# A change to a kernel

A Trainium2 kernel in raw Bass. Each change is traced through the code before it is run; then its result is given, and at the end why.

## The inputs

From the reference program:

~~~python
kernel_name = 'mk_early_fusion_d1_tok_img1024_r4_7d7561'
~~~

The reference program's inputs, by name, type and shape:

~~~text
x: float32 [32, 3, 224, 224]
txt: float32 [32, 128, 256]
L0_tok_W_embed: float32 [768, 256]
L0_tok_b_embed: float32 [256]
L0_tok_pos_embed: float32 [1, 196, 256]
L0_attn_Wq: float32 [8, 32, 32]
L0_attn_Wk: float32 [8, 32, 32]
L0_attn_Wv: float32 [8, 32, 32]
L0_attn_W1: float32 [256, 256]
L0_attn_W2: float32 [256, 256]
L0_attn_gn_w: float32 [256]
L0_attn_gn_b: float32 [256]
L0_ffn_gate_w: float32 [8, 256]
L0_ffn_w1: float32 [8, 256, 1024]
L0_ffn_w2: float32 [8, 1024, 256]
~~~

## The kernel

This version passes the check below. Parts that the changes do not touch are left out, as marked.

~~~python
from contextlib import ExitStack
import concourse.bass as bass
from concourse import mybir
F32 = mybir.dt.float32
F16 = mybir.dt.float16
U32 = mybir.dt.uint32
I32 = mybir.dt.int32
ALU = mybir.AluOpType
ACT = mybir.ActivationFunctionType
AX = mybir.AxisListType
RADD_MAX = bass.bass_isa.ReduceOp.max
P = 128
B = 32
SIDE, PATCH = 14, 16
CIN = 3
WPIX = SIDE * PATCH
NPATCH = SIDE * SIDE
NTXT = 128
S = NPATCH + NTXT
D = 256
DH = D // P
HEADS, HD = 8, 32
HPH = P // HD
HP = NPATCH // 2
CH = ((0, HP), (HP, HP), (NPATCH, NTXT))
NE, FF = 8, 1024
FO = FF // P
CAP = 2 * S // NE
PAD = CAP + 1
SIZES = (3, 4, 4, 4, 4, 4, 4, 3, 2)
NG = len(SIZES)
G = max(SIZES)
FIRST = tuple(sum(SIZES[:g]) for g in range(NG + 1))
GROUP = tuple((g, s) for g in range(NG) for s in range(SIZES[g]))
NX = NG * NE
SL = G * CAP
NC = -(-SL // P)
ROWS = NE * G
ROUNDS = (CAP + 7) // 8
NSENT = ROUNDS * 8 - CAP
RW = S + NSENT
EPS = 1e-5
GUESS = float(0x5F3759DF - 0x00400000 - 0x40000000)
JH = PATCH // 2
CI = CIN * PATCH
ES = CIN * PATCH * PATCH // P
EX = 2 * CI
LEFT = ES
XS = 2048.0
WH = DH * FF
WP = 2 * WH
NA = 3
AQ, AW = 0, 1
RQ, RV, RK, RG = 0, 1, 2, 3
NR = 5
PASSES = ((0, 0), (1, 0), (0, 1))
NH = 3
C_DQ = 0
C_MASK = C_DQ + DH * S
C_KD = C_MASK + HEADS * P
C_FULL = C_KD + HEADS
C_BD = C_FULL + DH
C_ID = C_BD + P
C_ROW = C_ID + P
ROW_SIZES = tuple(sorted(set(SIZES)))
C_ALL = C_ROW + len(ROW_SIZES)
NSMALL = DH * NE + 2 * DH
C_IDX = 3 * P
GAP = {1: 1, 2: 5, 3: 3, 4: 4, 5: 3, 6: 5, 7: 4, 8: 3, 9: 5, 10: 3, 11: 1, 12: 2}
WARM = {1: 3, 2: 10, 3: 4, 4: 7, 6: 7, 7: 5, 8: 3, 10: 9, 12: 3}
GAP_ROUTE = 6
GAP_ROUND = 4
GAP_REST = 8
MIX = ((0, 2, 0, 0, D + NE), (1, 2, D + NE, 0, P), (1, 3, D + NE, P, D + NE), (2, 3, 0, 0, D + NE))
COST = {"gather": 0.648, "mm1": 6 * 0.324, "mm2": 12 * 0.324, "back": 1.3}
def chunks(g):
    n = SIZES[g] * CAP
    return tuple((k0, min(P, n - k0)) for k0 in range(0, n, P))
def group_of(e):
    return e // NE
def on_vector(e):
    return (1, 3) if group_of(e) >= NG - 2 else (3,)
def vector_pairs(e):
    return sum(len(on_vector(k)) for k in range(e))
def fetched(e):
    return 16 * sum(SIZES[group_of(k)] for k in range(e % 2, e + 1, 2))
def pieces(e):
    return sum(len(chunks(group_of(k))) for k in range(e))
def images_before(n, half):
    return (n - half + 1) // 2
QUICK = {"mask": 3, 8: 1, 10: 2, 2: 1, "post": 1, "norm2": 1, 4: ROUNDS}
CALM = ({"mask": 3, 8: 1, 1: 1, 2: 1, "post": 1, 4: 1}, {"mask": ROUNDS})
def calm(g):
    return 0 < g and g + 1 < NG
def rounds_behind(i, where, left):
    if i < FIRST[1]:
        return None, 0
    g, s = GROUP[i][0] - 1, GROUP[i][1]
    if calm(g):
        n = CALM[s].get(where, 0) if s < 2 else 0
    else:
        n = QUICK.get(where, 0) if s == 0 else 0
    return g, min(n, left.get(g, ROUNDS))
def attention_steps():
    left, front = {}, []
    def put(gap, step, i=None, where=None):
        front.append((gap, step))
        if where is not None:
            choose(i, where)
    def choose(i, where):
        g, n = rounds_behind(i, where, left)
        for _ in range(n):
            left[g] = left.get(g, ROUNDS) - 1
            front.append((0, ("choose", g, ROUNDS - 1 - left[g])))
            if not left[g]:
                front.append((0, ("topk", g)))
    put(0, ("attn", 0, 0))
    put(0, ("norm1", 0))
    for p in (1, 2, 3, 4):
        put(GAP[p], ("attn", 0, p))
    for i in range(B):
        g, s = GROUP[i]
        more = i + 1 < B
        for p in (5, 6, 7):
            put(GAP[p], ("attn", i, p))
        if g and s == 0:
            put(0, ("turnp", g - 1))
            put(0, ("choose", g - 1, -1))
        choose(i, "mask")
        put(GAP[8], ("attn", i, 8), i, 8)
        if more:
            put(0, ("attn", i + 1, 0))
        if s == 1 and calm(g - 1):
            put(0, ("index", g - 1))
        put(GAP[9], ("attn", i, 9))
        if more:
            put(0, ("norm1", i + 1))
        put(GAP[10], ("attn", i, 10), i, 10)
        if more:
            put(GAP[1], ("attn", i + 1, 1), i, 1)
            put(GAP[2], ("attn", i + 1, 2), i, 2)
        put(0, ("post", i), i, "post")
        if more:
            put(GAP[3], ("attn", i + 1, 3))
        put(0, ("norm2", i), i, "norm2")
        if more:
            put(GAP[4], ("attn", i + 1, 4), i, 4)
        elif g:
            choose(i, 4)
        put(GAP[11], ("attn", i, 11))
        if g and s == 0 and not calm(g - 1):
            put(0, ("index", g - 1))
        put(GAP[12], ("attn", i, 12))
        if i + 1 == FIRST[g + 1]:
            put(GAP_ROUTE if g + 1 == NG else 0, ("soft", g))
    g = NG - 1
    put(GAP_ROUTE, ("turnp", g))
    put(0, ("choose", g, -1))
    for r in range(ROUNDS):
        put(GAP_ROUND, ("choose", g, r))
    put(0, ("topk", g))
    put(0, ("index", g))
    put(GAP_REST, ("rest",))
    return front
def expert_steps():
    def begin(e):
        return [("mm1", e, 0), ("mm1", e, 1)] + ([("gather", e + 1, hf) for hf in range(DH)] if (e + 1) % NE else [])
    parts, steps = [], [("gather", 0, hf) for hf in range(DH)] + begin(0)
    for e in range(NX):
        steps += [("mm1", e, 2), ("mm1", e, 3)] + ([("back", e - 1)] if e else [])
        steps += [("mm1", e, f) for f in range(4, FO)]
        halves = [[("mm2", e, dh, half) for dh in range(DH)] for half in range(2)]
        if (e + 1) % NE:
            steps += begin(e + 1) + halves[0] + halves[1]
        elif e + 1 < NX:
            parts.append(steps)
            steps = [("gather", e + 1, hf) for hf in range(DH)] + halves[0] + begin(e + 1) + halves[1]
        else:
            steps += halves[0] + halves[1] + [("back", e)]
    return parts + [steps]
def prepare_steps():
    at = {}
    def put(key, kind, n, k=None, *parts):
        for a in parts or (None,):
            at.setdefault(key, []).append((kind, n) if k is None else (kind, n, k, a))
    put(("attn", 0, 6), "reduce", 0, 0, 0, 1)
    put(("attn", 0, 6), "reduce", 0, 1, 0, 1)
    put(("attn", 0, 9), "scales", 0)
    put(("norm1", 1), "reduce", 1, 0, 0, 1)
    put(("attn", 1, 4), "hi", 0, 0, 0, 1)
    put(("attn", 1, 5), "hi", 0, 1, 0, 1)
    put(("attn", 1, 6), "lo", 0, 0, 0, 1)
    put(("attn", 1, 6), "reduce", 1, 1, 0, 1)
    put(("norm1", 2), "scales", 1)
    put(("norm1", 2), "lo", 0, 1, 0, 1)
    put(("attn", 2, 4), "hi", 1, 0, 0, 1)
    put(("attn", 2, 5), "hi", 1, 1, 0, 1)
    put(("attn", 2, 6), "lo", 1, 0, 0, 1)
    put(("norm1", 3), "lo", 1, 1, 0, 1)
    put(("attn", 3, 6), "reduce", 2, 0, 0, 1)
    put(("attn", 3, 6), "reduce", 2, 1, 0, 1)
    for n in range(2, NE):
        e = n - 1
        if n > 2:
            put(("mm2", e - 2, 1, 0), "reduce", n, 0, 0)
            put(("mm2", e - 2, 1, 1), "reduce", n, 0, 1)
            put(("mm1", e - 1, 4), "reduce", n, 1, 0)
            put(("mm1", e - 1, 6), "reduce", n, 1, 1)
        put(("mm1", e, 1), "scales", n)
        put(("mm2", e - 1, 0, 0), "hi", n, 0, 0)
        put(("mm2", e - 1, 0, 1), "hi", n, 0, 1)
        put(("mm1", e, 2), "lo", n, 0, 0)
        put(("mm1", e, 2), "hi", n, 1, 0)
        put(("mm1", e, 3), "lo", n, 0, 1)
        put(("mm1", e, 4), "hi", n, 1, 1)
        put(("mm1", e, 5), "lo", n, 1, 0)
        put(("mm1", e, 7), "lo", n, 1, 1)
    return at
def opens(step):
    if step[0] != "attn" or GROUP[step[1]][0] == 0 or GROUP[step[1]][1] != 1:
        return step[0] == "rest"
    return step[2] == (12 if calm(GROUP[step[1]][0] - 1) else 7)
def with_exponentials(steps):
    merged, owed, ready = [], None, False
    for step in steps:
        if owed is not None and step == ("turnp", owed):
            merged += ([("prob", owed)] if ready else [("exp", owed), ("prob", owed)])
            owed, ready = None, False
        merged.append(step)
        if step[0] == "soft" and 2 <= step[1]:
            owed, ready = step[1], False
        elif step[0] == "soft":
            merged += [("exp", step[1]), ("prob", step[1])]
        elif owed is not None and not ready and step[0] == "mm1" and step[2] == (3 if owed == NG - 2 else 1):
            merged.append(("exp", owed))
            ready = True
        elif owed is not None and ready and step[0] == "attn":
            merged.append(("prob", owed))
            owed, ready = None, False
    return merged
def plan():
    front, parts, at = attention_steps(), expert_steps(), prepare_steps()
    steps, back, share, done, spent = [], [], 0.0, 0.0, 0.0
    def put(step):
        steps.append(step)
        steps.extend(at.get(step, []))
    for k, (gap, step) in enumerate(front):
        done += gap
        while back and spent + COST[back[0][0]] / 2 <= share * done:
            spent += COST[back[0][0]]
            put(back.pop(0))
        put(step)
        if opens(step):
            for left in back:
                put(left)
            back, ahead = parts.pop(0), front[k + 1:]
            stop = next((n + 1 for n, (_, later) in enumerate(ahead) if opens(later)), len(ahead))
            done, spent = 0.0, 0.0
            share = sum(COST[b[0]] for b in back) / max(1.0, sum(gap for gap, _ in ahead[:stop]))
    for left in back:
        put(left)
    return with_exponentials(steps)
def build(nc, x, txt, We, be, pos, Wq, Wk, Wv, W1, W2, gnw, gnb, gate, w1, w2, const, out):
    ctx = ExitStack()
    with ctx:
        def sb(name, shape, dt=F32):
            return ctx.enter_context(nc.sbuf_tensor(name, shape, dt))
        sems = []
        def sem(name):
            h = ctx.enter_context(nc.semaphore(name))
            sems.append(h)
            return h
        wscr = nc.dram_tensor("w_split", (NE, 2, P, WP), F16, kind="Internal").ap()
        scr_x = [nc.dram_tensor(f"x_split{k}", (G * S, 2 * D), F16, kind="Internal").ap() for k in range(3)]
        scr_slot = nc.dram_tensor("choice_slot", (ROWS * CAP, 2), F32, kind="Internal").ap()
        out_rows = out.rearrange("b s d -> (b s) d")
        cst = sb("cst", [P, C_ALL])
        dq = cst[:, C_DQ:C_MASK].rearrange("p (h s) -> p h s", h=DH)
        mask = cst[:, C_MASK:C_KD].rearrange("p (h n) -> p h n", h=HEADS)
        kd = cst[:, C_KD:C_FULL]
        full = cst[:, C_FULL:C_BD]
        bd = cst[:, C_BD:C_ID]
        ident = cst[:, C_ID:C_ROW]
        ident16 = sb("ident16", [P, P], F16)
        we = sb("we", [P, ES, D])
        posb = sb("posb", [P, 2, D])
        aw = sb("aw", [P, 2, NA, DH, P], F16)
        vsum = sb("vsum", [P, DH])
        wv = sb("wv", [P, DH, P])
        w2g = sb("w2g", [P, DH, D + NE])
        undo = sb("undo", [P, 4])
        gn = sb("gn", [P, 2, DH])
        gateT = sb("gateT", [P, DH, NE])
# ... lines 294 to 341 left out
        val = sb("val", [ROWS, 2, RW])
        top = sb("top", [ROWS, ROUNDS * 8])
        topi = sb("topi", [ROWS, ROUNDS * 8], U32)
        pack = sb("pack", [ROWS, CAP, 2])
        xhl = sb("xhl", [P, 2, 3, 2, D], F16)
# ... lines 347 to 358 left out
        def half_of(n, k):
            return raw[(2 * n + k) % 4]
        def hidden(e):
            n = SIZES[group_of(e)] * CAP
            return h1[:, e % 2, :, :, :].rearrange("p k f n -> p (k f n)")[:, 0:2 * FO * n]\
                .rearrange("p (k f n) -> p k f n", k=2, f=FO)
        def split_half(n, k, part):
            return wr[:, n % 2, k, part, :].rearrange("p (a b) -> p a b", a=2)
# ... lines 367 to 377 left out
        pa = ctx.enter_context(nc.psum_tensor("pa", [P, 4, 512], F32))
        pf = ctx.enter_context(nc.psum_tensor("pf", [P, 4, 512], F32))
        turned = pf[:, 0:2, 0:G * PAD].bitcast(F16).rearrange("p b (k s n) -> p b k s n", k=2, s=G)
        def taken(e, hf):
            n = SIZES[group_of(e)]
            return xin[:, e % 2, hf, :, 0:n * CAP].rearrange("p k (s n) -> p k s n", s=n)
# ... lines 384 to 397 left out
        mm = [sem("mm_" + n) for n in names]
        (M_EMB, M_XT, M_Q, M_G, M_ST, M_SA, M_SB, M_RET, M_ROW, M_RT, M_W2, M_NEAR) = mm
        m_wT, c_wT, m_fold = sem("mm_wT"), sem("c_wT"), sem("mm_fold")
        c_gate, m_w2T, c_w2T, m_w2G, c_w2G = (sem(n) for n in ("c_gate", "mm_w2T", "c_w2T", "mm_w2gate", "c_w2gate"))
        c_h, c_st, c_mv, c_rs, c_xh = (sem("c_" + n) for n in ("h", "st", "mv", "rs", "xh"))
        c_xThi, c_xT, c_q, c_k, c_rT, c_kt, c_th, c_s2, c_s2b, c_state = (
            sem("c_" + n) for n in ("xT_hi", "xT", "q", "k", "rT", "kt", "th", "s2", "s2b", "state"))
        c_scA, c_scB, c_sq, c_ss, c_rg, c_rn, c_oT, c_h2 = (
            sem("c_" + n) for n in ("scA", "scB", "sq", "ss", "rg", "rn", "oT", "h2"))
        c_st2, c_mv2, c_rs2, c_nb2, c_xs, c_hi, c_lo, c_std, c_near, c_far, c_lg = (
            sem("c_" + n) for n in ("st2", "mv2", "rs2", "nb2", "xs", "hi", "lo", "std", "near", "far", "lg"))
        c_soft, c_exp, c_prob, m_pT, c_val, c_top, c_pick, m_iT, c_idx = (
            sem("c_" + n) for n in ("soft", "exp", "prob", "pT", "val", "top", "pick", "iT", "idx"))
        m_g, c_g, c_slout, c_gs = sem("mm_gather"), sem("c_gather"), sem("c_slout"), sem("c_gs")
# ... lines 412 to 417 left out
        def patches(t, j, c):
            rows = SIDE // 2
            return t[:, rows * c:rows * (c + 1), :].rearrange("p a (b j) -> p a b j", j=PATCH)[:, :, :, j]
        n_x = 16 * 2 * (CIN + 2)
        def gains(e):
            return e + 1 if e < NE else NE + group_of(e)
        steps = plan()
        with nc.Block(no_gpsimd_drain=True) as block:
            @block.sync
            def _(sp):
                def load_image(i):
                    def rows(c, shift):
                        return x[i, c].rearrange("(a i) w -> i a w", i=PATCH)[:, :, shift:WPIX]
                    for half in range(2):
                        for c in range(CIN):
                            q = CI * half + PATCH * c
                            sp.dma_start(xt[q:q + PATCH, :, 0:WPIX - JH * half], rows(c, JH * half)).then_inc(d_x, 16)
                        q = EX + PATCH * half
                        sp.dma_start(xt[q:q + PATCH, :, :], rows(half, 0)).then_inc(d_x, 16)
                        sp.dma_start(xe[q:q + PATCH, :, 0:WPIX - JH * half], rows(2, JH * half)).then_inc(d_x, 16)
                def load_text(i):
                    sp.dma_start(h[:, i % 2, 2, :], txt[i]).then_inc(d_h[i % 2], 16)
                def load_raw(n, k):
                    dst = half_of(n, k)
                    for a in range(2):
                        if k == 0:
                            sp.dma_start(dst[:, a, :], w1[n, P * a:P * (a + 1), :]).then_inc(d_raw[(2 * n + k) % 4], 16)
                        else:
                            sp.dma_start(dst[:, a, :].rearrange("p (o d) -> p o d", d=D),
                                         w2[n, FF // 2 * a:FF // 2 * (a + 1), :].rearrange("(o p) d -> p o d", p=P))\
                                .then_inc(d_raw[(2 * n + k) % 4], 16)
# ... lines 449 to 472 left out
                for step in steps:
# ... lines 474 to 483 left out
                    elif step[0] == "attn" and step[2] == 11:
                        i = step[1]
                        g, s = GROUP[i]
                        sp.wait_ge(c_hi, i + 1)
                        sp.wait_ge(c_lo, i + 1)
# ... lines 489 to 495 left out
                        sp.dma_start(rows[NPATCH:S],
                                     xhl[:, i % 2, 2, :, :].rearrange("p k d -> p (k d)")).then_inc(d_xh[i % 2], 16)
                    elif step[0] == "post":
                        i = step[1]
                        sp.wait_ge(c_h2, i + 1)
# ... lines 501 to 521 left out
            def _(pe):
                def embed(i):
                    if i == 0:
                        pe.wait_ge(d_we, 16 * 6)
                    pe.wait_ge(d_x, n_x * (i + 1))
                    pe.wait_ge(c_xe, i + 1)
                    for c in range(2):
                        for j in range(ES):
                            last = pe.matmul(pa[0:HP, 0, D * c:D * (c + 1)], patches(xt, j, c), we[:, j, :],
                                             start=j == 0, stop=j == ES - 1)
                    last.then_inc(M_EMB, 1)
                def turn(src, dst, bank):
                    for hf in range(DH):
                        for c, (t0, n) in enumerate(CH):
                            last = pe.transpose(dst[:, bank + hf, t0:t0 + n], src[0:n, c, P * hf:P * (hf + 1)],
                                                ident[0:n, 0:n])
                    return last
# ... lines 539 to 554 left out
                def turn_output_weights():
                    pe.wait_ge(s_v, 4)
                    for hf in range(DH):
                        for dh in range(DH):
                            o = P * (DH * hf + dh)
                            last = pe.transpose(pf[:, 0, o:o + P], w2g[:, hf, P * dh:P * (dh + 1)], ident)
                    last.then_inc(m_w2T, 1)
                def fold_gate():
                    pe.wait_ge(c_w2T, 1)
                    for hf in range(DH):
                        for dh in range(DH):
                            last = pe.matmul(pf[:, 0, NE * hf:NE * (hf + 1)], w2T[:, DH * hf + dh, :], gateT[:, dh, :],
                                             start=dh == 0, stop=dh == DH - 1)
                    last.then_inc(m_w2G, 1)
                def project_q(i):
                    pe.wait_ge(c_k, i + 1)
                    if i == 0:
                        pe.wait_ge(c_ready, 1)
                    for n, (wp, xp) in enumerate(PASSES):
                        if xp:
                            pe.wait_ge(c_xT, i + 1)
                        for hf in range(DH):
                            last = pe.matmul(pa[:, hf, 0:S], aw[:, wp, AQ, hf, :], xT[:, xp, hf, :],
                                             start=n == 0, stop=n == 2, skip_group_check=True)
                    last.then_inc(M_Q, 1)
                def gated(i):
                    pe.wait_ge(c_q, i + 1)
                    for m in range(2):
                        for hf in range(DH):
                            for k, (wp, xp) in enumerate(PASSES):
                                last = pe.matmul(pa[:, m, 0:S], aw[:, wp, AW + m, hf, :], xT[:, xp, hf, :],
                                                 start=hf == 0 and k == 0, stop=hf == DH - 1 and k == 2)
                    last.then_inc(M_G, 1)
                def state(i):
                    pe.wait_ge(c_kt, i + 1)
                    pe.wait_ge(c_s2, i + 1)
                    for hf in range(DH):
                        for c in range(2):
                            o = P * (2 * hf + c)
                            last = pe.matmul(pa[:, 0, o:o + P], kt[0:HP, c, P * hf:P * (hf + 1)],
                                             xh[0:HP, c, P * hf:P * (hf + 1)], start=True, stop=True)
                    last.then_inc(M_ST, 1)
                def scores(c, place):
                    t0, n = CH[c]
                    for head in range(HEADS):
                        hf, r = head // HPH, head % HPH
                        a = slice(HD * r, HD * (r + 1))
                        o = 256 * place + P * hf
                        last = pe.matmul(pa[0:n, r, o:o + n], kT[a, hf, t0:t0 + n], qT[a, hf, t0:t0 + n],
                                         start=True, stop=True)
                    return last
# ... lines 606 to 612 left out
                                      start=c == 1, stop=False, skip_group_check=True)
                    for c, (t0, n) in enumerate(CH):
                        for head in range(HEADS):
                            hf, r = head // HPH, head % HPH
                            last = pe.matmul(pa[HD * r:HD * (r + 1), hf, t0:t0 + n],
                                             xh[0:n, c, HD * head:HD * (head + 1)], sc[0:n, c, head, 0:n],
                                             start=False, stop=True, skip_group_check=True)
                    last.then_inc(M_RET, 1)
                def rows(i):
                    g, s = GROUP[i]
                    pe.wait_ge(c_rT, i + 1)
                    if g and s == 0:
                        pe.wait_ge(c_val, g)
                    for c, (t0, n) in enumerate(CH):
                        bank, o = (2, D * c) if c < 2 else (3, 0)
                        for hf in range(DH):
                            last = pe.matmul(pa[0:n, bank, o + P * hf:o + P * (hf + 1)], rT[:, hf, t0:t0 + n],
                                             wv[:, hf, :], start=True, stop=True)
                        if c:
                            last.then_inc(M_ROW, 1)
                def mix(i):
                    pe.wait_ge(c_oT, i + 1)
                    if i == 0:
                        pe.wait_ge(c_w2G, 1)
                    for c, bank, o, d0, d1 in MIX:
                        t0 = CH[c][0]
                        for hf in range(DH):
                            last = pe.matmul(pa[:, bank, o:o + d1 - d0], oT[:, hf, t0:t0 + P], w2g[:, hf, d0:d1],
                                             start=hf == 0, stop=hf == DH - 1)
                    last.then_inc(M_W2, 1)
                def route_near(i):
                    pe.wait_ge(c_xT, i + 1)
                    if i == 0:
                        pe.wait_ge(c_gate, 4)
                    else:
                        pe.wait_ge(c_far, i)
                    for c, (t0, _) in enumerate(CH):
                        o = 2 * NE * c
                        for k, (xp, m) in enumerate(((0, 2 * NE), (1, NE))):
                            for hf in range(DH):
                                last = pe.matmul(pa[:, 3, o:o + m], xT[:, xp, hf, t0:t0 + P],
                                                 gate16[:, hf, :, :].rearrange("p k e -> p (k e)")[:, 0:m],
                                                 start=k == 0 and hf == 0, stop=k == 1 and hf == DH - 1,
                                                 skip_group_check=True)
                    last.then_inc(M_NEAR, 1)
                def keep_clock(n):
                    for _ in range(n):
                        pe.matmul(pf[:, 3, 0:4 * P], ident16[:, :], ident16[:, :].unsqueeze(1).broadcast_to([P, 4, P]),
                                  start=True, stop=True)
                def attention(i, p):
                    if p == 0:
                        if i == 0:
                            fold_weights()
                        embed(i)
                    elif p == 1:
                        pe.wait_ge(c_xh, i + 1)
                        turn(xh, pa, 0).then_inc(M_XT, 1)
                        if i == 0:
                            turn_output_weights()
                    elif p == 2:
                        project_q(i)
                    elif p == 3:
                        gated(i)
                        route_near(i)
                        if i == 0:
                            fold_gate()
                    elif p == 4:
                        state(i)
                    elif p == 5:
                        pe.wait_ge(c_state, 2 * i + 1)
                        pe.wait_ge(c_near, i + 1)
                        g, s = GROUP[i]
                        if g and s == 1 and not calm(g - 1):
                            pe.wait_ge(c_idx, g)
                        scores(0, 0)
                        scores(1, 1).then_inc(M_SA, 1)
                    elif p == 6:
                        pe.wait_ge(c_scA, i + 1)
                        scores(2, 0).then_inc(M_SB, 1)
                    elif p == 7:
                        retain(i)
                    elif p == 8:
                        rows(i)
                    elif p == 9:
                        pe.wait_ge(c_rn, 2 * i + 2)
                        turn(rn, pa, 2).then_inc(M_RT, 1)
                    elif p == 10:
                        mix(i)
                def turn_choice(g):
                    pe.wait_ge(c_prob, g + 1)
                    for c, (t0, n) in enumerate(CH):
                        last = pe.transpose(pa[0:NE * SIZES[g], 3, t0:t0 + n], prob[0:n, c, 0:NE * SIZES[g]],
                                            ident[0:n, 0:n])
                    last.then_inc(m_pT, 1)
                def turn_index(g):
                    pe.wait_ge(c_pick, g + 1)
                    if calm(g):
                        pe.wait_ge(c_rn, 2 * FIRST[g + 1] + 4)
                    elif g + 1 < NG:
                        pe.wait_ge(c_near, FIRST[g + 1] + 2)
                    else:
                        pe.wait_ge(c_far, B)
                    n = NE * SIZES[g]
                    pe.transpose(pa[0:CAP, 3, C_IDX:C_IDX + n], pack[0:n, :, 0], ident[0:n, 0:n]).then_inc(m_iT, 1)
                def gather(e, hf):
                    g = group_of(e)
                    if hf == 0:
                        pe.wait_ge(d_gath[e % 2], fetched(e))
                    if e % NE:
                        pe.wait_ge(c_gelu, FO * (e - 1) + hf + 1)
                    elif e:
                        pe.wait_ge(c_gelu, FO * e - 1 + hf)
                    for part in range(2):
                        for s in range(SIZES[g]):
                            o = D * part + P * hf
                            last = pe.transpose(turned[:, hf, part, s, 0:CAP], xg[0:CAP, e % 2, s, o:o + P],
                                                ident16[0:CAP, 0:CAP])
                    last.then_inc(m_g, 1)
                def first(e, f):
                    m, n = FO * e + f, SIZES[group_of(e)] * CAP
                    if f == 0:
                        pe.wait_ge(c_g, DH * (e + 1))
                        if e < NE:
                            pe.wait_ge(p_lo, 4 * e + 2)
                        else:
                            pe.wait_ge(d_w[0][e % 2], 16 * ((e - NE) // 2 + 1))
                    if f in (2, 3) and (e + 1) % NE:
                        pe.wait_ge(c_g, DH * (e + 1) + f - 1)
                    if m >= 2:
                        pe.wait_ge(c_gelu, m - 1)
                    k = 0
                    for hf in range(DH):
                        for wp, xp in ((0, 0), (1, 0), (0, 1)):
                            o = FF * hf + P * f
                            last = pe.matmul(pf[:, m % 2, 0:n], wr[:, e % 2, 0, wp, o:o + P], xin[:, e % 2, hf, xp, 0:n],
                                             start=k == 0, stop=k == 5)
                            k += 1
                    last.then_inc(m_1, 1)
                def second(e, dh, half):
                    n = SIZES[group_of(e)] * CAP
                    if dh == 0 and half == 0:
                        if e < NE:
                            pe.wait_ge(p_lo, 4 * e + 4)
                        else:
                            pe.wait_ge(d_w[1][e % 2], 16 * ((e - NE) // 2 + 1))
                        if e:
                            pe.wait_ge(c_y, pieces(e))
                        pe.wait_ge(c_hl, 4 * e + 2)
                    if dh == 0 and half == 1:
                        pe.wait_ge(c_hl, 4 * e + 4)
                    k = 3 * FO // 2 * half
                    for f in range(FO // 2 * half, FO // 2 * (half + 1)):
                        for wp, hp in PASSES:
                            o = D * f + P * dh
                            last = pe.matmul(pf[:, 2 + dh, 0:n], wr[:, e % 2, 1, wp, o:o + P],
                                             hidden(e)[:, hp, f, :], start=k == 0, stop=k == 3 * FO - 1)
                            k += 1
                    if half:
                        last.then_inc(m_2, 1)
                def turn_back(e):
                    pe.wait_ge(c_yT, e + 1)
                    for c, (k0, n) in enumerate(chunks(group_of(e))):
                        bank, o = (2, D * c) if c < 2 else (3, 0)
                        for dh in range(DH):
                            last = pe.transpose(pf[0:n, bank, o + P * dh:o + P * (dh + 1)], yT[:, dh, k0:k0 + n],
                                                ident)
                    last.then_inc(m_b, 1)
                first_window = next(k for k, step in enumerate(steps) if opens(step))
                for k, step in enumerate(steps):
                    if step[0] == "attn":
                        if k <= first_window:
                            keep_clock(WARM.get(step[2], 0))
                        attention(*step[1:])
                    elif step[0] == "turnp":
                        turn_choice(step[1])
                    elif step[0] == "index":
                        turn_index(step[1])
                    elif step[0] == "gather":
# ... lines 791 to 798 left out
            def _(act):
                def load_weights(e, k):
                    if e < NE or e >= NX:
                        return
                    if e < NE + 2:
                        act.wait_ge(p_out[e % 2], 32 * (NE // 2))
                    act.dma_start(wr[:, e % 2, k, :, :].rearrange("p a b -> p (a b)"), wscr[e % NE, k])\
                        .then_inc(d_w[k][e % 2], 16)
# ... lines 807 to 830 left out
                def take_left(i):
                    def col(t, j):
                        return t[EX:P, :, :].rearrange("p a (b j) -> p a b j", j=PATCH)[:, :, :, j:j + 2]
                    act.wait_ge(d_x, n_x * (i + 1))
                    act.copy(col(xt, 0), col(xt, LEFT))
                    act.copy(col(xt, 2), col(xt, JH + LEFT))
                    act.copy(col(xt, 4), col(xe, LEFT)).then_inc(c_xe, 1)
# ... lines 838 to 864 left out
                def leading_rows(i):
                    act.wait_ge(c_nb2, i + 1)
                    if i:
                        act.wait_ge(c_lo, i)
                    for c in range(3):
                        last = act.activation(xs[:, c, :], h2[:, i % 2, c, :], ACT.Identity, bias=nb2[:, c:c + 1],
                                              scale=rs2[:, c:c + 1])
                    last.then_inc(c_xs, 1)
                    act.wait_ge(c_xs, i + 1)
                    if i >= 2:
                        act.wait_ge(d_xh[i % 2], 32 * (i // 2))
                    act.copy(xhl[:, i % 2, :, 0, :], xs[:, :, :]).then_inc(c_hi, 1)
                def first(e, f):
# ... lines 878 to 883 left out
                    if f == FO - 1:
                        load_weights(e + 2, 0)
                    if f % 2 and f // 2 not in on_vector(e):
                        act.wait_ge(c_gelu, m + 1)
                        if f == 1 and e >= 2:
# ... lines 889 to 891 left out
                def second(e):
                    n = SIZES[group_of(e)] * CAP
                    if e:
                        act.wait_ge(m_b, e)
                    for dh in range(DH):
                        act.wait_ge(m_2, DH * e + dh + 1)
                        last = act.copy(yT[:, dh, 0:n], pf[:, 2 + dh, 0:n])
                    last.then_inc(c_yT, 1)
                    load_weights(e + 2, 1)
                def weigh(e):
                    act.wait_ge(m_b, e + 1)
                    act.wait_ge(c_gs, gains(e))
                    if e >= 2:
                        act.wait_ge(d_scat, 16 * pieces(e - 1))
                    for c, (k0, n) in enumerate(chunks(group_of(e))):
                        bank, o = (2, D * c) if c < 2 else (3, 0)
                        act.activation(y[0:n, e % 2, c, :], pf[0:n, bank, o:o + D], ACT.Copy,
                                       scale=gs[0:n, group_of(e) % 2, e % NE, c:c + 1]).then_inc(c_y, 1)
# ... lines 910 to 912 left out
                for k, step in enumerate(steps):
                    if late is not None and (k <= first_window or step[0] in ("mm2", "norm2", "rest")
                                             or step[0] == "soft" and not calm(step[1])):
                        leading_rows(late)
                        late = None
# ... lines 918 to 942 left out
            def _(dve):
                def measure(src, stats, means, n, c_stats, c_means):
                    for c in range(3):
                        last = dve.bn_stats(stats[:, c, :], src[:, c, :])
                    last.then_inc(c_stats, 1)
                    dve.wait_ge(c_stats, n)
                    for c in range(3):
                        last = dve.bn_aggr(means[:, c, :], stats[:, c, :])
                    last.then_inc(c_means, 1)
# ... lines 952 to 970 left out
                def normalise(src, means, scale, out_, done):
                    for c in range(3):
                        last = dve.tensor_scalar(out_[:, c, :], src[:, c, :], means[:, c, 0:1], scale[:, c:c + 1],
                                                 ALU.subtract, ALU.mult)
                    last.then_inc(done, 1)
# ... lines 976 to 1035 left out
                def score_mask(c, place):
                    n = CH[c][1]
                    src = pa[0:n, :, 256 * place:256 * (place + 1)].rearrange("p r (h n) -> p r h n", h=2)[:, :, :, 0:n]
                    dst = sc[0:n, c, :, 0:n].rearrange("p (h r) n -> p r h n", h=2)
                    m = mask[0:n, :, 0:n].rearrange("p (h r) n -> p r h n", h=2)
                    return dve.tensor_tensor(dst, src, m, ALU.mult)
                def attention(i, p):
# ... lines 1043 to 1090 left out
                    elif p == 8:
# ... lines 1092 to 1098 left out
                        for k, (c0, c1, n) in enumerate(((0, 2, HP), (2, 3, NTXT))):
                            dve.tensor_tensor(
                                rn[0:n, c0:c1, :].rearrange("p c (h e) -> p c h e", h=HEADS),
                                pa[0:n, 2 + k, 0:D * (c1 - c0)].rearrange("p (c h e) -> p c h e", h=HEADS, e=HD),
                                rg[0:n, HEADS * c0:HEADS * c1].rearrange("p (c h) -> p c h", h=HEADS)
                                .unsqueeze(3).broadcast_to([n, c1 - c0, HEADS, HD]), ALU.mult).then_inc(c_rn, 1)
                    elif p == 9:
                        dve.wait_ge(M_RT, i + 1)
                        dve.wait_ge(c_s2b, i + 1)
                        for hf in range(DH):
# ... lines 1109 to 1111 left out
                def take_near(i):
                    dve.scalar_tensor_tensor(std[:, :], va[:, :], ung, rs[:, :], ALU.mult, ALU.mult).then_inc(c_std, 1)
                    dve.wait_ge(M_NEAR, i + 1)
                    dve.tensor_reduce(near[:, :, :], pa[:, 3, 0:6 * NE].rearrange("p (c k e) -> p c e k", c=3, k=2),
                                      AX.X, ALU.add).then_inc(c_std, 1)
                    dve.wait_ge(c_std, 2 * i + 2)
                    dve.tensor_tensor(near[:, :, :], near[:, :, :], std[:, :].unsqueeze(2).broadcast_to([P, 3, NE]),
                                      ALU.mult).then_inc(c_near, 1)
                def first_norm(i):
                    dve.wait_ge(c_mv, i + 1)
                    inverse_root(mv[:, :, 1], va[:, :], rt[:, 0:3], rs[:, :], 1.0, 1.0, 9 * i, c_rs)
                    normalise(h[:, i % 2, :, :], mv, rs, xh, c_xh)
                def post(i):
                    dve.wait_ge(M_W2, i + 1)
                    if i >= 2:
# ... lines 1127 to 1129 left out
                    dve.tensor_tensor(h2[0:HP, i % 2, 1, :].rearrange("p (b d) -> p b d", b=2),
                                      pa[0:HP, 2:4, D + NE:D + NE + P],
                                      h[0:HP, i % 2, 1, :].rearrange("p (b d) -> p b d", b=2), ALU.add)
                    dve.tensor_tensor(h2[:, i % 2, 2, :], pa[:, 3, 0:D], h[:, i % 2, 2, :], ALU.add)\
                        .then_inc(c_h2, 1)
                    dve.wait_ge(c_near, i + 1)
                    dve.tensor_tensor(far[:, 1, :], pa[:, 3, D + NE + P:2 * D + 2 * NE - P], near[:, 1, :], ALU.add)
                    dve.tensor_tensor(far[:, 0:3:2, :], pa[:, 2:4, D:D + NE], near[:, 0:3:2, :], ALU.add)\
                        .then_inc(c_far, 1)
                    dve.wait_ge(c_h2, i + 1)
                    measure(h2[:, i % 2, :, :], st2, mv2, i + 1, c_st2, c_mv2)
                def second_norm(i):
                    dve.wait_ge(c_mv2, i + 1)
                    if i:
                        dve.wait_ge(c_xs, i)
                    inverse_root(mv2[:, :, 1], va2[:, :], rt[:, 0:3], rs2[:, :], 1.0, XS, 9 * i, c_rs2)
                    dve.wait_ge(c_far, i + 1)
                    dve.tensor_tensor(lg[:, :, :, GROUP[i][1]], far[:, :, :],
                                      rs2[:, :].unsqueeze(2).broadcast_to([P, 3, NE]), ALU.mult).then_inc(c_lg, 1)
                    dve.scalar_tensor_tensor(nb2[:, :], mv2[:, :, 0], -1.0, rs2[:, :], ALU.mult, ALU.mult)\
                        .then_inc(c_nb2, 1)
                def softmax(g):
                    n = SIZES[g]
                    dve.wait_ge(c_lg, FIRST[g + 1])
                    dve.tensor_reduce(lmax[:, :, 0:n], lg[:, :, :, 0:n].rearrange("p c e s -> p c s e"), AX.X, ALU.max)\
                        .then_inc(c_soft, 1)
                    dve.wait_ge(c_soft, 4 * g + 1)
                    dve.tensor_tensor(ldif[:, :, :, 0:n], lg[:, :, :, 0:n],
                                      lmax[:, :, 0:n].unsqueeze(2).broadcast_to([P, 3, NE, n]), ALU.subtract)\
                        .then_inc(c_soft, 1)
                def probabilities(g):
                    n = SIZES[g]
                    dve.wait_ge(c_exp, g + 1)
                    dve.tensor_reduce(lsum[:, :, 0:n], lexp[:, :, :, 0:n].rearrange("p c e s -> p c s e"), AX.X, ALU.add)\
                        .then_inc(c_soft, 1)
                    dve.wait_ge(c_soft, 4 * g + 3)
                    dve.reciprocal(lrec[:, :, 0:n], lsum[:, :, 0:n]).then_inc(c_soft, 1)
                    dve.wait_ge(c_soft, 4 * g + 4)
                    dve.tensor_tensor(prob[:, :, 0:NE * n].rearrange("p c (e s) -> p c e s", e=NE), lexp[:, :, :, 0:n],
                                      lrec[:, :, 0:n].unsqueeze(2).broadcast_to([P, 3, NE, n]), ALU.mult)\
                        .then_inc(c_prob, 1)
                def choose(g, r):
                    n = NE * SIZES[g]
                    if r < 0:
                        dve.wait_ge(m_pT, g + 1)
                        dve.tensor_copy(val[0:n, 0, 0:S], pa[0:n, 3, 0:S]).then_inc(c_val, 1)
                        dve.wait_ge(c_val, g + 1)
                    else:
                        m = 3 * (ROUNDS * g + r)
                        k = slice(8 * r, 8 * r + 8)
                        src, dst = val[0:n, 0 if r == 0 else 1, :], val[0:n, 1, :]
                        if r:
                            dve.wait_ge(c_top, m)
                        dve.max(top[0:n, k], src).then_inc(c_top, 1)
                        dve.wait_ge(c_top, m + 1)
                        dve.max_index(topi[0:n, k], top[0:n, k], src).then_inc(c_top, 1)
                        dve.match_replace(dst, top[0:n, k], src, -1.0).then_inc(c_top, 1)
                def chosen(g):
                    n = NE * SIZES[g]
                    if g:
                        dve.wait_ge(d_c2, 16 * g)
                    dve.wait_ge(c_top, 3 * ROUNDS * (g + 1))
                    row = C_ROW + ROW_SIZES.index(SIZES[g])
                    dve.tensor_copy(pack[0:n, :, 1], top[0:n, NSENT:])
                    dve.tensor_scalar(pack[0:n, :, 0], topi[0:n, NSENT:], cst[0:n, row:row + 1], None, ALU.add)\
                        .then_inc(c_pick, 1)
                def index(g):
                    n = NE * SIZES[g]
                    dve.wait_ge(m_iT, g + 1)
                    if calm(g):
                        dve.wait_ge(M_RT, FIRST[g + 1] + 2)
                    if g >= 2:
                        for k in range(2):
                            dve.wait_ge(d_gath[k], fetched(NE * (g - 2) + NE - 2 + k))
                    dve.tensor_copy(idx[:, g % 2, 0:n], pa[0:CAP, 3, C_IDX:C_IDX + n]).then_inc(c_idx, 1)
                def place(g):
                    dve.wait_ge(d_tail, 16 * pieces(NE * (g + 1)) // NE)
                    if g >= 2:
                        dve.wait_ge(d_scat, 16 * pieces(NE * (g - 1)))
                    dve.tensor_scalar(slout[:, g % 2, :, :], slot[:, g % 2, :, :, 0], float(FIRST[g] * S), None, ALU.add)\
                        .then_inc(c_slout, 1)
                    if g:
                        dve.tensor_tensor(gs[:, g % 2, :, :], slot[:, g % 2, :, :, 1],
                                          wsc[:, :, 2:3].broadcast_to([P, NE, NC]), ALU.mult).then_inc(c_gs, 1)
                def gathered(e, hf):
                    dve.wait_ge(m_g, DH * e + hf + 1)
                    dve.tensor_copy(taken(e, hf), turned[:, hf, :, 0:SIZES[group_of(e)], 0:CAP]).then_inc(c_g, 1)
                def split(e, f):
                    q, k, n = (FO * e + f) // 2, f // 2, SIZES[group_of(e)] * CAP
                    hi, pair = hidden(e)[:, 0, f - 1:f + 1, :], h1f[:, q % NH, :, 0:n]
                    scale = wsc[:, e % NE, 1:2]
                    if k in on_vector(e):
                        if k != 3 and e >= 2:
                            dve.wait_ge(m_2, DH * (e - 1))
                        dve.wait_ge(c_gelu, 2 * q + 2)
                        dve.tensor_scalar(hi, pair, scale, None, ALU.mult).then_inc(c_hd, 1)
                        dve.wait_ge(c_hd, vector_pairs(e) + on_vector(e).index(k) + 1)
                    else:
                        dve.wait_ge(c_hh, FO // 2 * e - vector_pairs(e) + k - sum(j < k for j in on_vector(e)) + 1)
                    dve.scalar_tensor_tensor(hidden(e)[:, 1, f - 1:f + 1, :], pair, scale, hi, ALU.mult, ALU.subtract)\
                        .then_inc(c_hl, 1)
                def prepare_reduce(n, k, a):
                    if n >= 2:
                        dve.wait_ge(p_amr, n - 1)
                    j = 2 * n + k
                    dve.wait_ge(d_raw[j % 4], 32 * (j // 4 + 1))
                    o = 2 * a + k
                    last = dve.tensor_reduce(am[:, n % 2, o:o + 1], half_of(n, k)[:, a, :], AX.X, ALU.max,
                                             apply_absolute_value=True)
                    if k and a:
                        last.then_inc(p_am, 1)
                def prepare_scales(n):
                    dve.wait_ge(p_amr, n + 1)
                    if n >= 2:
                        for k in range(2):
                            dve.wait_ge(p_hi[k], 2 * (n - 1))
                    dve.scalar_tensor_tensor(amc[:, :], amr[:, 0:2], 1e-18, amr[:, 2:4], ALU.max, ALU.max).then_inc(p_sc, 1)
                    dve.wait_ge(p_sc, 4 * n + 1)
                    dve.tensor_scalar(pw[:, :].bitcast(I32), amc[:, :].bitcast(I32), 0x7F800000, None,
                                      ALU.bitwise_and).then_inc(p_sc, 1)
                    dve.wait_ge(p_sc, 4 * n + 2)
                    dve.reciprocal(pinv[:, :], pw[:, :]).then_inc(p_sc, 1)
                    dve.wait_ge(p_sc, 4 * n + 3)
                    dve.tensor_scalar(wscale[:, n % 2, :], pinv[:, :], 2.0 ** 14, None, ALU.mult)
                    dve.tensor_scalar(wsc[:, n, 0:1], pw[:, 0:1], 2.0 ** -14 / XS, None, ALU.mult)
                    dve.tensor_scalar(wsc[:, n, 1:2], pinv[:, 0:1], 2.0 ** 6, None, ALU.mult)
                    dve.scalar_tensor_tensor(wsc[:, n, 2:3], pw[:, 0:1], 2.0 ** -20, pw[:, 1:2], ALU.mult, ALU.mult)\
                        .then_inc(p_sc, 1)
                def prepare_lo(n, k, a):
                    dve.wait_ge(p_sc, 4 * n + 4)
                    dve.wait_ge(p_hi[k], 2 * n + a + 1)
                    dve.scalar_tensor_tensor(split_half(n, k, 1)[:, a, :], half_of(n, k)[:, a, :],
                                             wscale[:, n % 2, k:k + 1], split_half(n, k, 0)[:, a, :],
                                             ALU.mult, ALU.subtract).then_inc(p_lo, 1)
                def gain_first(e):
                    if e == 0:
                        dve.wait_ge(d_tail, 16 * len(chunks(0)))
                    dve.wait_ge(p_sc, 4 * e + 4)
                    dve.tensor_scalar(gs[:, 0, e, :], slot[:, 0, e, :, 1], wsc[:, e, 2:3], None, ALU.mult).then_inc(c_gs, 1)
                dve.memset(aw32[:, RQ:RK + 1, :, :], 0.0).then_inc(c_zero, 1)
                dve.memset(h[:, :, 0:2, :], 0.0)
                dve.memset(h2[:, :, :, :], 0.0)
                dve.memset(sq[:, :, :], 0.0)
# ... lines 1273 to 1282 left out
                for step in steps:
                    if owed is not None and step[0] in ("gather", "mm1", "mm2"):
                        split(*owed)
                        owed = None
                    if step[0] == "attn":
                        attention(*step[1:])
                    elif step[0] == "norm1":
                        first_norm(step[1])
                    elif step[0] == "post":
                        post(step[1])
                    elif step[0] == "norm2":
                        second_norm(step[1])
                    elif step[0] == "gather":
# ... lines 1296 to 1304 left out
                    elif step[0] == "topk":
                        chosen(step[1])
                    elif step[0] == "index":
                        index(step[1])
                    elif step[0] == "mm2" and step[2:] == (0, 0):
                        if step[1] % NE == 0:
# ... lines 1311 to 1320 left out
            def _(pool):
# ... lines 1322 to 1337 left out
                def decay_keys(i):
                    if i == 0:
                        pool.wait_ge(d_cst, 16)
                    pool.wait_ge(c_xh, i + 1)
                    if i:
                        pool.wait_ge(M_ST, i)
                    pool.tensor_tensor(
                        kt[0:HP, :, :].rearrange("p c (h e) -> p c h e", h=HEADS),
                        xh[0:HP, 0:2, :].rearrange("p c (h e) -> p c h e", h=HEADS),
                        kd[0:HP, :].unsqueeze(1).unsqueeze(3).broadcast_to([HP, 2, HEADS, HD]), ALU.mult).then_inc(c_kt, 1)
                def fetch(e):
                    g = group_of(e)
                    if e % NE == 0:
                        pool.wait_ge(c_idx, g + 1)
                        for k in range(2):
                            pool.wait_ge(d_xh[k], 32 * images_before(FIRST[g + 1], k))
                    if e >= 2:
                        pool.wait_ge(m_g, DH * (e - 1))
# ... lines 1356 to 1361 left out
                def add_back(e):
                    g = group_of(e)
                    if e % NE == 0:
                        pool.wait_ge(c_slout, g + 1)
                        for k in range(2):
                            pool.wait_ge(d_out[k], 32 * images_before(FIRST[g + 1], k))
                    pool.wait_ge(c_y, pieces(e + 1))
                    if e:
# ... lines 1370 to 1375 left out
                for step in steps:
                    if step[0] == "attn":
                        attention(*step[1:])
                    elif step[0] == "norm1":
                        decay_keys(step[1])
                    elif step[0] == "index":
                        fetch(NE * step[1])
                        fetch(NE * step[1] + 1)
# ... lines 1384 to 1419 left out
_INS = ["x", "txt", "L0_tok_W_embed", "L0_tok_b_embed", "L0_tok_pos_embed", "L0_attn_Wq", "L0_attn_Wk",
        "L0_attn_Wv", "L0_attn_W1", "L0_attn_W2", "L0_attn_gn_w", "L0_attn_gn_b", "L0_ffn_gate_w",
        "L0_ffn_w1", "L0_ffn_w2"]
def kernel(**inputs):
# ... lines 1424 to 1429 left out
    for name, a in [(n, inputs[n]) for n in _INS] + [("constants", constants())]:
        a = _np.ascontiguousarray(a)
        arrays[f"in_{name}_dram"] = a
        args.append(nc.dram_tensor(f"in_{name}_dram", a.shape, _mybir.dt.from_np(a.dtype), kind="ExternalInput").ap())
    args.append(nc.dram_tensor("out_dram", (B, S, D), F32, kind="ExternalOutput").ap())
# ... lines 1435 to 1438 left out
~~~

## The check

Each version is built for the chip and then run in the instruction-level simulator with its race detector on. The run must end, and the outputs must be finite and agree with the reference within bounds. A version can fail by a data race, a semaphore race, a deadlock, NaN or inf, wrong values, a read of memory that it has not written, or a refusal by the build. The simulator fills memory that was never written with NaN and refuses most reads of bytes that still belong to an earlier tile. The race detector takes semaphore waits and drains, with what follows from them, as order. Queue order serves between TensorE's matmuls and transposes, except in the row-tile case below; on another engine it does not order a compute instruction's write after an earlier compute instruction's read, whatever the distance. It also counts as data races, when nothing orders them, two engines on one PSUM bank and 32-partition quadrant, reads included; two matmuls from different row tiles of one tiling mode into one bank and quadrant; and two Pool instructions in which different Q7 cores both read or both write the same 16 partitions, the cores being counted from each operand's start partition. A wait on an engine's compute instruction covers its earlier compute instructions. Most reads of SBUF or PSUM bytes last written under another tensor's name are refused, padding included.

## Change 1, to the kernel above

~~~diff
--- before.py
+++ after.py
@@ -88,7 +88,7 @@
     return sum(len(chunks(group_of(k))) for k in range(e))
 def images_before(n, half):
     return (n - half + 1) // 2
-QUICK = {"mask": 3, 8: 1, 10: 2, 2: 1, "post": 1, "norm2": 1, 4: ROUNDS}
+QUICK = {"mask": ROUNDS}
 CALM = ({"mask": 3, 8: 1, 1: 1, 2: 1, "post": 1, 4: 1}, {"mask": ROUNDS})
 def calm(g):
     return 0 < g and g + 1 < NG
@@ -130,7 +130,7 @@
         put(GAP[8], ("attn", i, 8), i, 8)
         if more:
             put(0, ("attn", i + 1, 0))
-        if s == 1 and calm(g - 1):
+        if g and s == (1 if calm(g - 1) else 0):
             put(0, ("index", g - 1))
         put(GAP[9], ("attn", i, 9))
         if more:
@@ -148,8 +148,6 @@
         elif g:
             choose(i, 4)
         put(GAP[11], ("attn", i, 11))
-        if g and s == 0 and not calm(g - 1):
-            put(0, ("index", g - 1))
         put(GAP[12], ("attn", i, 12))
         if i + 1 == FIRST[g + 1]:
             put(GAP_ROUTE if g + 1 == NG else 0, ("soft", g))
@@ -219,7 +217,7 @@
 def opens(step):
     if step[0] != "attn" or GROUP[step[1]][0] == 0 or GROUP[step[1]][1] != 1:
         return step[0] == "rest"
-    return step[2] == (12 if calm(GROUP[step[1]][0] - 1) else 7)
+    return step[2] == (12 if calm(GROUP[step[1]][0] - 1) else 4)
 def with_exponentials(steps):
     merged, owed, ready = [], None, False
     for step in steps:
~~~

### Trace

1. The hunks in order.
- `QUICK` becomes `{"mask": ROUNDS}`. The Vector rounds of `choose` for a non-calm group move to one point, touching `val`, `top`, `topi`, `c_top`.
- The `index` step is now put after `("attn", i + 1, 0)` for calm and non-calm groups alike. It touches `pack`, `pa` bank 3, `idx`, `m_iT`, `c_idx`, `c_pick`.
- The old `index` step after `("attn", i, 11)` is removed.
- `opens` takes part 4 instead of 7 for a non-calm predecessor, which moves the start of the first expert window.

2. Constants. S = 196 + 128 = 324, CAP = 81, ROUNDS = 11. `FIRST` is 0, 3, 7, 11, 15, 19, 23, 27, 30, 32 and NG = 9. `calm(g)` holds for g = 1..7. Inside the image loop g - 1 is 0..7, so the only non-calm predecessor is group 0, reached at i = 3 (g = 1, s = 0). Group 8 is handled after the loop and is unchanged.

3. Are all rounds of group 0 still emitted, once and in order? At i = 3 the list holds `turnp 0`, `choose 0 -1`, then `choose(3, "mask")` with min(11, 11) rounds, 0 to 10, then `topk 0`. Later lookups of "8", "post" and the rest return 0. `left[0]` is 0. The count is right.

4. Do back-to-back rounds race on `val`? Round 1 waits `c_top` >= 3, which covers the three instructions of round 0. Its `max_index` follows `c_top` >= m + 1. `match_replace` in place comes directly after the `max_index` that reads `src`, and this pair lies within one round, so the move does not change its spacing or its waits. `chosen(0)` waits `c_top` >= 33. The move adds no unordered pair.

5. The new order around i = 3 is: `attn 3 8`, `attn 4 0`, `index 0`, `attn 3 9`, `norm1 4`, `attn 3 10`, `attn 4 1`, `attn 4 2`, `post 3`, `attn 4 3`, `norm2 3`, `attn 4 4`. Formerly `index 0` came after `attn 3 11`, hence after `attn 4 3`.

6. What does TensorE wait for in `turn_index(0)`? First `pe.wait_ge(c_pick, 1)`, met by `chosen(0)`, whose step is earlier in the list. Then `calm(0)` is false and 1 < 9, so the branch is `pe.wait_ge(c_near, FIRST[g + 1] + 2)`, that is `c_near` >= 5.

7. Who brings `c_near` to 5? The printed increment is in `take_near(i)`, once per image. The wait `c_near, i + 1` in part 5 agrees with one per image. The fifth is `take_near(4)`, which first waits `M_NEAR` >= 5. `M_NEAR` rises once per `route_near(i)`, so value 5 needs `route_near(4)`, called from `attention(4, 3)` on TensorE. The line calling `take_near` is left out, but its own wait settles the dependence.

8. Could `attention(4, 3)` be issued before the stalled wait? TensorE walks `steps` in list order, and `attn 4 3` stands six steps after `index 0`. A wait in its instruction stream holds what follows. TensorE has so far issued `route_near` for images 0, 1, 2 and 3, so `M_NEAR` is at most 4 and `c_near` at most 4. The wait for 5 can never be met.

9. Does the planner's merging move `index 0`? Expert steps are interleaved only after `opens`, now at `attn 4 4`, later than the stall. `with_exponentials` only inserts `exp` and `prob`. The relative order stays.

10. Calm groups for comparison: `index` at s == 1 keeps its old place and waits `c_rn` >= 2·FIRST[g + 1] + 4. For g = 1 this is 18, met by part 8 of image 8, already issued. Those remain fine.

11. Window count: parts open at s == 1 of groups 1..8 and at `rest`, nine in all, equal to the nine lists in `parts`. Moving to part 4 keeps the count, and `index 0` still precedes the gathers. Nothing breaks in the planner.

12. Vector then sits in `index(0)` on `m_iT` >= 1, and Pool's `fetch(0)` on `c_idx` >= 1, both downstream of the same transpose. No access before the stall lost an ordering in the printed lines. The forecast is a certain circular wait: TensorE waits at `turn_index(0)` for a result of its own later `route_near(4)`.

Verdict before the run: it deadlocks (chance of passing: 2 in 100).

### Result

The version deadlocked.

~~~text
DeadlockException: Deadlock detected!
simulate(): machine quiescent with 53 timeline(s) still parked — deadlock:
  core 0 I-15577: parked on SemWait { wait: SyncWait { sync_type: semaphore, id: 135, ant_name: Some("mm_xT"), wait_mode: sem_ge_imm, wait_value: Some(5), wait_reg: None }, receive_overhead_ns: 8 }
  core 0 I-1628: parked on SemWait { wait: SyncWait { sync_type: semaphore, id: 185, ant_name: Some("c_near"), wait_mode: sem_ge_imm, wait_value: Some(5), wait_reg: None }, receive_overhead_ns: 29 }
[cut]
~~~

## Trying a fix

Steps 6 to 8 found it: I-1628, parked on c_near >= 5, is turn_index(0); the message's mm_xT >= 5 needs the later attn 4 1. The message is cut. The transpose needs c_rn >= 8 instead, and Vector's bank 3 read needs M_RT >= 4.

~~~diff
--- before.py
+++ after.py
@@ -708,5 +708,5 @@
                         pe.wait_ge(c_rn, 2 * FIRST[g + 1] + 4)
                     elif g + 1 < NG:
-                        pe.wait_ge(c_near, FIRST[g + 1] + 2)
+                        pe.wait_ge(c_rn, 2 * FIRST[g + 1] + 2)
                     else:
                         pe.wait_ge(c_far, B)
@@ -1197,4 +1197,6 @@
                     if calm(g):
                         dve.wait_ge(M_RT, FIRST[g + 1] + 2)
+                    elif g + 1 < NG:
+                        dve.wait_ge(M_RT, FIRST[g + 1] + 1)
                     if g >= 2:
                         for k in range(2):
~~~

Part 8 of image 3 brings c_rn to 8 before index 0, and it follows the earlier reads of bank 3. M_RT >= 4 keeps Vector's copy after part 9's transposes; c_oT, likely raised by Vector's part 9, then holds mix(3). The new risk is Pool: fetch(0) now waits for image 2's rows before norm1 4, and left-out Pool work might be needed first. The earlier expert window is a smaller risk. Chance of passing: 77 in 100.

The patched version passed the check.

The run confirms that `index` 0 can stand before part 9 of image 3; the patched version was not run on a chip. The patch cures the cycle and keeps the whole change. Without the `M_RT` wait, Vector's index copy and part 9's transposes could be on `pa` bank 3 and the same quadrants at once, which the check counts as a data race. The `M_RT` line was not tested alone. The left-in `c_idx` wait in part 5 of image 4 is likely redundant now. The Pool risk and `c_oT` rested on left-out lines.

## Why change 1 failed

The deciding rule, from the code and the message, is that a wait can never be met when the increment it needs depends on work behind that wait in the same stream.

In the passing kernel `index` 0 followed `("attn", 3, 11)`, so `route_near(4)` had already been issued. The `c_idx` wait in part 5 then kept the scores of image 4 off `pa` bank 3 until Vector had copied the index.

The hang page of the Trainium skill names unsatisfiable waits as a cause, so a chip would hang too (not run).

The trace in hindsight. The forecast was right. Steps 6 to 8 decided it, but one count is false: step 8 says `attn 4 3` "stands six steps after `index 0`". By the list in step 5 it is the seventh, after `attn 3 9`, `norm1 4`, `attn 3 10`, `attn 4 1`, `attn 4 2` and `post 3`. The cycle is unaffected.

Step 7 rested on a left-out line that calls `take_near`; the parked wait settles that the fifth increment never came. The failing run stopped before `index` 1, so it could not test step 10. The patched version ran to the end with the calm waits, the rounds of step 4 and the window of step 11 unchanged, which bears those steps out.

To carry over. When a step is moved earlier in a shared schedule, recompute each wait inside it and check that the instruction supplying the awaited count does not depend, directly or through another engine, on anything behind that wait on the waiting engine.
